# A change to a kernel

A Trainium2 kernel in raw Bass. Each change is traced through the code before it is run; then its result is given, and at the end why.

## The inputs

From the reference program:

~~~python
kernel_name = 'mk_dlrm_tower_d1_rec_r8_bd6c0c'
~~~

The reference program's inputs, by name, type and shape:

~~~text
dense_ctx: float32 [2048, 16]
ids: int32 [2048, 40]
tbl_0: float32 [1250, 32]
tbl_1: float32 [125000, 32]
tbl_2: float32 [125000, 32]
tbl_3: float32 [1000, 32]
tbl_4: float32 [1250, 32]
tbl_5: float32 [12500, 32]
tbl_6: float32 [12500, 32]
tbl_7: float32 [12500, 32]
tbl_8: float32 [1250, 32]
tbl_9: float32 [1250, 32]
tbl_10: float32 [12500, 32]
tbl_11: float32 [125000, 32]
tbl_12: float32 [1250, 32]
tbl_13: float32 [1000, 32]
tbl_14: float32 [1250, 32]
tbl_15: float32 [1250, 32]
tbl_16: float32 [125000, 32]
tbl_17: float32 [1000, 32]
tbl_18: float32 [1250, 32]
tbl_19: float32 [12500, 32]
tbl_20: float32 [12500, 32]
tbl_21: float32 [1000, 32]
tbl_22: float32 [12500, 32]
tbl_23: float32 [12500, 32]
tbl_24: float32 [1000, 32]
tbl_25: float32 [1250, 32]
tbl_26: float32 [1000, 32]
tbl_27: float32 [12500, 32]
tbl_28: float32 [12500, 32]
tbl_29: float32 [1250, 32]
tbl_30: float32 [12500, 32]
tbl_31: float32 [1000, 32]
tbl_32: float32 [125000, 32]
tbl_33: float32 [1250, 32]
tbl_34: float32 [1000, 32]
tbl_35: float32 [1000, 32]
tbl_36: float32 [1250, 32]
tbl_37: float32 [1250, 32]
tbl_38: float32 [1250, 32]
tbl_39: float32 [1000, 32]
W_top1: float32 [796, 512]
b_top1: float32 [512]
W_top2: float32 [512, 256]
b_top2: float32 [256]
W_top3: float32 [256, 1]
L0_rec_W: float32 [780, 32, 32]
~~~

## The kernel

This version passes the check below. Lines that stand in the diff are not repeated here, as marked.

~~~python
from contextlib import ExitStack
import numpy as np
import concourse.bass as bass
from concourse import mybir
B, F, D = 2048, 40, 32
P = 128
NB = 256
G = B // NB
T = NB // P
FC = P // D
C = F // FC
PARTS = 4
NCTX = 16
N1, N2 = 512, 256
M1, M2 = N1 // P, N2 // P
UNITS = [(ci, cj) for cj in range(C) for ci in range(cj + 1)]
NU = len(UNITS)
START = [c * (c + 1) // 2 for c in range(C + 1)]
UPB = 8
NZ = (NU + 1 + UPB - 1) // UPB
SLOTS = 5
SPLITS = 5
TILES = 2 * C + FC * (NU - C)
# ... lines 24 to 33 stand in the diff
    full = u - cj
    return 2 * cj + q if ci == cj else 2 * C + FC * full + q
def split_of(u):
    return tile_of(u, 0) // (FC * SU)
def fields_of(u, q, s):
    ci, cj = UNITS[u]
    if ci == cj:
        return FC * cj + (s + 1 + q) % FC, FC * cj + s
    return FC * ci + q, FC * cj + s
# ... lines 43 to 56 stand in the diff
        def ps(name, shape, dt):
# ... lines 58 to 75 stand in the diff
        ctx_t = sb("ctx_t", [P, NB], F32)
        w1_s = sb("w1_s", [P, NZ, N1], F32)
        w2_s = sb("w2_s", [P, M1, N2], F32)
        w3_s = sb("w3_s", [P, M2], F32)
        b1_s = sb("b1_s", [P, M1], F32)
        b2_s = sb("b2_s", [P, M2], F32)
        h1 = sb("h1", [P, M1, NB], F32)
        h2 = sb("h2", [P, M2, NB], F32)
        y_s = sb("y_s", [1, NB], F32)
# ... lines 85 to 93 stand in the diff
        gathered = [sem(f"gathered{s}") for s in range(SLOTS)]
# ... lines 95 to 107 stand in the diff
        y_ready = sem("y_ready")
        multiplied = sem("multiplied")
        reduced = sem("reduced")
        ctx_added = sem("ctx_added")
        z_copied = sem("z_copied")
        ctx_loaded = sem("ctx_loaded")
# ... lines 114 to 120 stand in the diff
                pool.wait_ge(ids_ready[c], g * 16 + 16)
                if not first or c >= SLOTS:
                    pool.wait_ge(transposed, g * C + (c - SLOTS + 1))
                pool.sem_inc(chunk_begun, 1)
                for t in range(T):
                    for f in range(FC):
                        k = t * FC + f
                        pool.indirect_dma_start(
                            out=rows[:, slot, t, f * D:(f + 1) * D], out_offset=None,
                            in_=tables[FC * c + f],
                            in_offset=bass.IndirectOffsetOnAxis(ap=idx[:, c, k:k + 1], axis=0),
                        ).then_inc(gathered[slot], 16)
        def gathered_value(g, c):
            per = 16 * T * FC
            return g * (per * C // SLOTS) + per * (c // SLOTS + 1)
        @block.gpsimd
        def _(pool):
            gather_group(pool, 0, True)
            with pool.Fori(1, G) as g:
                gather_group(pool, g, False)
        @block.sync
# ... lines 142 to 155 stand in the diff
                sp.wait_ge(gathered[c % SLOTS], gathered_value(g, c))
                sp.dma_start(idx[:, c, :], ids[:, bass.ds(g + 1, 1), c, :].rearrange("p a k -> p (a k)")).then_inc(ids_ready[c], 16)
            def load_ctx(g):
                sp.dma_start(ctx_t[0:NCTX, :], ctx[:, bass.ds(g * NB, NB)]).then_inc(ctx_loaded, 16)
# ... lines 160 to 178 stand in the diff
            sp.dma_start(w3_s[:, :], w3).then_inc(mlp_weights, 16)
            sp.dma_start(b1_s[:, :], b1).then_inc(mlp_weights, 16)
            sp.dma_start(b2_s[:, :], b2).then_inc(mlp_weights, 16)
            for c in range(C // 2, C):
                reload_ids(0, c)
            with sp.Fori(1, G - 1) as g:
                sp.wait_ge(ctx_added, g)
                load_ctx(g)
                for c in range(C // 2):
                    reload_ids(g, c)
                store_y(g - 1, bank_x_uses(g) + Y_USES)
                for c in range(C // 2, C):
                    reload_ids(g, c)
# ... lines 192 to 222 stand in the diff
            if ci == 0:
                v.wait_ge(stack_ready, g * C + (cj + 1))
            v.wait_ge(y_ready, g * NU + (p + 1))
            if p >= 2:
                v.wait_ge(reduced, g * NU + (p - 1))
            elif p == 0 and not first:
                v.wait_ge(reduced, g * NU)
            nc.vector.tensor_tensor(
# ... lines 231 to 278 stand in the diff
                a.wait_ge(multiplied, g * NU + START[c - SLOTS + 1])
            elif not young:
                a.wait_ge(multiplied, g * NU - NU + START[c + C - SLOTS + 1])
            nc.scalar.activation(x_chunk[:, c % SLOTS, :], p_x[:, 0:NB], ACT.Copy).then_inc(bank_x_read, 1)
            if not young:
# ... lines 284 to 295 stand in the diff
                nc.scalar.activation(h1[:, i, :], p_x[:, 0:NB], ACT.Relu,
                                     bias=b1_s[:, i:i + 1]).then_inc(bank_x_read, 1)
            elif i < M1 + M2:
                m = i - M1
                nc.scalar.activation(h2[:, m, :], p_x[:, 0:NB], ACT.Relu,
                                     bias=b2_s[:, m:m + 1]).then_inc(bank_x_read, 1)
            else:
# ... lines 303 to 340 stand in the diff
            scalar_group(a, G - 1, last=True)
            for i in range(PIECES):
                piece_out(a, G - 1, i, False)
        def transpose_chunk(t, n, c, bank_uses, young):
            t.wait_ge(x_low, n + 1)
            if not (young and c == 0):
                t.wait_ge(stack_ready, n)
                t.wait_ge(bank_x_read, bank_uses)
# ... lines 349 to 359 stand in the diff
                t.wait_ge(stack_ready, g * C + (cj + 1))
            if first and (p == 0 or split_of(p) > max(split_of(u) for u in range(p))):
                t.wait_ge(s_placed[split_of(p)], N_PLACED)
            if p >= 2:
                t.wait_ge(multiplied, g * NU + (p - 1))
            elif p == 0 and not first:
                t.wait_ge(multiplied, g * NU)
            for q in range(n_tiles(p)):
# ... lines 368 to 383 stand in the diff
            if m == 0 and k >= 2:
                t.wait_ge(z_copied, g * NZ + (k - 1))
            elif p == 0 and not first:
                t.wait_ge(z_copied, g * NZ)
            t.wait_ge(multiplied, g * NU + (p + 1))
            for q in range(n_tiles(p)):
                begin = not any(n_tiles(u) > q for u in range(UPB * k, p))
                end = k < NZ - 1 and not any(n_tiles(u) > q for u in range(p + 1, UPB * (k + 1)))
                last = nc.tensor.matmul(p_z[D * q:D * q + D, k % 2, 0:NB], sel_s[:, m, :],
                                        prod[:, p % 2, q, :], start=begin, stop=end)
            last.then_inc(reduced, 1)
        def add_ctx(t, g):
            t.wait_ge(ctx_loaded, g * 16 + 16)
            for q in range(FC):
                last = nc.tensor.matmul(p_z[D * q:D * q + D, (NZ - 1) % 2, 0:NB], selc_s[:, q, :], ctx_t[:, :],
                                        start=False, stop=True)
            last.then_inc(ctx_added, 1)
        def dense_piece(t, g, i, bank_uses):
            if i == 0:
                t.wait_ge(z_copied, g * NZ + NZ)
            t.wait_ge(bank_x_read, bank_uses)
            if i < M1:
                for k in range(NZ):
                    last = nc.tensor.matmul(p_x[:, 0:NB], w1_s[:, k, i * P:(i + 1) * P], z[:, k, :],
                                            start=k == 0, stop=k == NZ - 1)
            elif i < M1 + M2:
                m = i - M1
                for k in range(M1):
                    last = nc.tensor.matmul(p_x[:, 0:NB], w2_s[:, k, m * P:(m + 1) * P], h1[:, k, :],
                                            start=k == 0, stop=k == M1 - 1)
            else:
                for k in range(M2):
                    last = nc.tensor.matmul(p_x[0:1, 0:NB], w3_s[:, k:k + 1], h2[:, k, :],
                                            start=k == 0, stop=k == M2 - 1)
            last.then_inc(piece_done, 1)
# ... lines 419 to 430 stand in the diff
                interact(t, g, p, first)
            reduce(t, g, NU - 2, first)
            reduce(t, g, NU - 1, first)
            add_ctx(t, g)
# ... lines 435 to 446 stand in the diff
            t.wait_ge(mlp_weights, 16 * 5)
            with t.Fori(1, G - 1) as g:
                tensor_group(t, g)
            uses = tensor_group(t, G - 1, last=True)
            for i in range(PIECES):
                dense_piece(t, G - 1, i, uses + i)
def _layouts():
    pair_of = {}
    for i in range(F):
        for j in range(i + 1, F):
            pair_of[i, j] = pair_of[j, i] = len(pair_of) // 2
    tile_pairs = np.zeros((TILES, FC), np.int64)
    z_pair = np.full(NZ * P, -1, np.int64)
    seen = set()
    for u in range(NU):
        for q in range(n_tiles(u)):
            for s in range(FC):
                pair = pair_of[fields_of(u, q, s)]
                tile_pairs[tile_of(u, q), s] = pair
                if pair not in seen:
                    seen.add(pair)
                    z_pair[(u // UPB) * P + D * q + FC * (u % UPB) + s] = pair
    for r in range(NCTX):
        z_pair[(NU // UPB) * P + D * (r // FC) + FC * (NU % UPB) + r % FC] = F * (F - 1) // 2 + r
    sel = np.zeros((P, UPB, D), np.float32)
    for s in range(FC):
        for m in range(UPB):
            sel[D * s:D * s + D, m, FC * m + s] = 1
# ... lines 475 to 485 stand in the diff
    w = w.reshape(CU, FC, FC, D, D)
    w1 = np.zeros((NZ * P, N1), np.float32)
    w1[z_pair >= 0] = a["W_top1"][z_pair[z_pair >= 0]]
    arrays = {
        "ids_in": ids,
        "ctx_in": a["dense_ctx"].T,
        "w_in": w.transpose(1, 3, 0, 2, 4).reshape(P, CU, P),
        "wt_in": w.transpose(1, 4, 0, 2, 3).reshape(P, CU, P),
        "w1_in": w1.reshape(NZ, P, N1).transpose(1, 0, 2),
        "b1_in": a["b_top1"].reshape(M1, P).T,
        "w2_in": a["W_top2"].reshape(M1, P, N2).transpose(1, 0, 2),
        "b2_in": a["b_top2"].reshape(M2, P).T,
# ... lines 498 to 503 stand in the diff
    arrays = {k: np.ascontiguousarray(v) for k, v in {**arrays, **tables}.items()}
    nc = bacc.Bacc("TRN2", target_bir_lowering=False, num_devices=1)
    aps = {k: nc.dram_tensor(k, v.shape, mybir.dt.from_np(v.dtype), kind="ExternalInput").ap()
# ... lines 507 to 513 stand in the diff
~~~

## The check

Each version is built for the chip and then run in the instruction-level simulator with its race detector on. The run must end, and the outputs must be finite and agree with the reference within bounds. A version can fail by a data race, a semaphore race, a deadlock, NaN or inf, wrong values, a read of memory that it has not written, or a refusal by the build. The simulator fills memory that was never written with NaN and refuses most reads of bytes that still belong to an earlier tile.

## Change 1, to the kernel above

~~~diff
--- before.py
+++ after.py
@@ -24,10 +24,18 @@
 CU = TILES // FC
 SU = CU // SPLITS
 PIECES = M1 + M2 + 1
-F32, BF16, I32, U32 = mybir.dt.float32, mybir.dt.bfloat16, mybir.dt.int32, mybir.dt.uint32
+NS = 16
+EXPONENT = 0x7F800000
+TINY = 2.0 ** -60
+X_EXP, S_EXP = 13, 12
+F32, F16, BF16 = mybir.dt.float32, mybir.dt.float16, mybir.dt.bfloat16
+I32, U32 = mybir.dt.int32, mybir.dt.uint32
+AX = mybir.AxisListType
 ALU, ACT = mybir.AluOpType, mybir.ActivationFunctionType
-LEAD_H, LEAD_R, LEAD_L, LEAD_T = 6, 5, 4, 3
-PIECE_AT = {1: 0, 2: 1, 4: 2, 5: 3, 6: 4, 8: 5, 9: 6}
+LEAD_S, LEAD_L, LEAD_T = 6, 4, 3
+PIECE_AT = {1: 0, 2: 1, 4: 2, 5: 3, 9: 4, 10: 5, 11: 6}
+TURN_AT = {UPB * k + 6: k for k in range(NZ - 1)} | {49: NZ - 1}
+UNDO_AT = {UPB * k + 8 - (k > 0): k for k in range(NZ - 1)} | {50: NZ - 1}
 SPLIT_AT = {-6: 0, -5: 1, 1: 2, 7: 3, 18: 4}
 def tile_of(u, q):
     ci, cj = UNITS[u]
@@ -43,14 +51,21 @@
 def n_tiles(u):
     return 2 if UNITS[u][0] == UNITS[u][1] else FC
 EARLY = sum(START[c] < LEAD_T for c in range(C))
-Y_USES = PIECES + sum(0 <= START[c] - LEAD_T <= max(PIECE_AT) for c in range(C))
-def bank_x_uses(g):
-    return g * (C + PIECES) + (EARLY - PIECES)
 def chunks_at(p, lead):
     own = [(c, False) for c in range(C) if START[c] - lead == p]
     nxt = [(c, True) for c in range(C) if START[c] - lead + NU == p]
     return own + nxt
-def build(nc, ids, ctx, w, wt, w1, b1, w2, b2, w3, sel, selc, eyef, tables, out):
+def bank_x_steps(p, first=False, last=False):
+    steps = [("chunk", c, nxt) for c, nxt in chunks_at(p, LEAD_T) if not (nxt and last)]
+    steps += [("turn", TURN_AT[p], False)] if p in TURN_AT else []
+    steps += [("undo", UNDO_AT[p], False)] if p in UNDO_AT else []
+    steps += [("dense", PIECE_AT[p], False)] if p in PIECE_AT and not first else []
+    return steps
+USES = sum(len(bank_x_steps(p)) for p in range(NU))
+Y_USES = sum(len(bank_x_steps(p)) for p in range(max(PIECE_AT) + 1))
+def bank_x_uses(g):
+    return g * USES + (EARLY - PIECES)
+def build(nc, ids, ctx, w, wt, w1, b1, w2, b2, w3, sel, selc, sel_undo, undo_rows, eyef, tables, out):
     with ExitStack() as stack:
         def sb(name, shape, dt):
             return stack.enter_context(nc.sbuf_tensor(name, shape, dt))
@@ -58,18 +73,30 @@
             return stack.enter_context(nc.psum_tensor(name, shape, dt))
         def sem(name):
             return stack.enter_context(nc.semaphore(name))
-        s_first = sb("s_first", [P, TILES, P], BF16)
-        s_second = sb("s_second", [P, TILES, P], BF16)
-        w_sum = sb("w_sum", [P, SU, P], F32)
-        w_swapped = sb("w_swapped", [P, SU, P], F32)
-        s_h = sb("s_h", [P, 2, SU, P], BF16)
-        s_m = sb("s_m", [P, 2, SU, P], BF16)
-        s_l = sb("s_l", [P, 2, SU, P], BF16)
+        s_parts = sb("s_parts", [P, TILES, P], F16)
+        w_sum = sb("w_sum", [P, CU, P], F32)
+        w_swapped = sb("w_swapped", [P, CU, P], F32)
+        s_h = sb("s_h", [P, 2, SU, P], F16)
+        s_l = sb("s_l", [P, 2, SU, P], F16)
+        w_max = sb("w_max", [P, SPLITS + 1], F32)
+        w_max_all = sb("w_max_all", [1, 3], F32)
+        ones = sb("ones", [1, P], F32)
+        s_power = sb("s_power", [P, 1], F32)
+        s_scale = sb("s_scale", [P, 1], F32)
+        undo_rows_s = sb("undo_rows_s", [NS, 2], F32)
+        undo_scale = sb("undo_scale", [NS, 1], F32)
+        sel_undo_f = sb("sel_undo_f", [NS, NZ, P], F32)
+        sel_undo_s = sb("sel_undo_s", [NS, NZ, P], BF16)
+        x_max = sb("x_max", [P, 2, T], F32)
+        x_clamped = sb("x_clamped", [P, 2, T], F32)
+        x_power = sb("x_power", [P, T, NS], F32)
+        x_scale = sb("x_scale", [P, 2, T], F32)
+        powers_t = sb("powers_t", [NS, NB], BF16)
+        undo = sb("undo", [P, 2, NB], F32)
         idx = sb("idx", [P, C, T * FC], I32)
         rows = sb("rows", [P, SLOTS, T, P], F32)
-        parts = sb("parts", [P, 2, T * FC, PARTS, D], BF16)
-        rest = sb("rest", [P, 2, T * FC, D], F32)
-        x_stack = sb("x_stack", [P, F, NB], BF16)
+        parts = sb("parts", [P, 2, T, PARTS, P], F16)
+        x_stack = sb("x_stack", [P, F, NB], F16)
         x_chunk = sb("x_chunk", [P, SLOTS, NB], F32)
         prod = sb("prod", [P, 2, FC, NB], F32)
         z = sb("z", [P, NZ, NB], F32)
@@ -85,9 +112,9 @@
         sel_s = sb("sel_s", [P, UPB, D], F32)
         selc_s = sb("selc_s", [P, FC, D], F32)
         eye_f = sb("eye_f", [P, P], F32)
-        eye_b = sb("eye_b", [P, P], BF16)
+        eye_h = sb("eye_h", [P, P], F16)
         p_y = ps("p_y", [P, 2, FC, NB], F32)
-        p_stack = ps("p_stack", [P, FC, NB], BF16)
+        p_stack = ps("p_stack", [P, FC, NB], F16)
         p_x = ps("p_x", [P, 512], F32)
         p_z = ps("p_z", [P, 2, 512], F32)
         ids_ready = [sem(f"ids_ready{c}") for c in range(C)]
@@ -95,13 +122,19 @@
         chunk_begun = sem("chunk_begun")
         consts = sem("consts")
         mlp_weights = sem("mlp_weights")
-        w_loaded = sem("w_loaded")
-        s_summed, s_high, s_rest, s_mid, s_parts = (sem(n) for n in
-                                                    ("s_summed", "s_high", "s_rest", "s_mid", "s_parts"))
+        w_loaded = [sem(f"w_loaded{k}") for k in range(SPLITS)]
+        wt_loaded = [sem(f"wt_loaded{k}") for k in range(SPLITS)]
+        w_maxed, w_turned, w_power_known, s_power_out, s_scaled = (
+            sem(n) for n in ("w_maxed", "w_turned", "w_power_known", "s_power_out", "s_scaled"))
+        s_summed, s_high, s_low = (sem(n) for n in ("s_summed", "s_high", "s_low"))
+        vector_step = sem("vector_step")
         s_placed = [sem(f"s_placed{k}") for k in range(SPLITS)]
         zeroed = sem("zeroed")
         eye_cast = sem("eye_cast")
-        x_high, x_rest, x_mid, x_low = (sem(n) for n in ("x_high", "x_rest", "x_mid", "x_low"))
+        x_maxed, x_scaled, x_high, x_low = (sem(n) for n in ("x_maxed", "x_scaled", "x_high", "x_low"))
+        x_clamp, x_powered = sem("x_clamp"), sem("x_powered")
+        turned, powers_copied, undo_made, undo_copied, undo_cast = (
+            sem(n) for n in ("turned", "powers_copied", "undo_made", "undo_copied", "undo_cast"))
         transposed = sem("transposed")
         stack_ready = sem("stack_ready")
         bank_x_read = sem("bank_x_read")
@@ -114,7 +147,7 @@
         piece_done = sem("piece_done")
         y_stored = sem("y_stored")
         block = stack.enter_context(nc.Block())
-        N_PLACED = 16 * 6 * FC
+        N_PLACED = 16 * PARTS * FC
         def gather_group(pool, g, first):
             for c in range(C):
                 slot = c % SLOTS
@@ -142,14 +175,10 @@
         def _(sp):
             for c in range(C):
                 sp.dma_start(idx[:, c, :], ids[:, 0, c, :]).then_inc(ids_ready[c], 16)
-            def load_w(k):
-                sp.dma_start(w_sum[:, :, :], w[:, k * SU:(k + 1) * SU, :]).then_inc(w_loaded, 16)
-                sp.dma_start(w_swapped[:, :, :], wt[:, k * SU:(k + 1) * SU, :]).then_inc(w_loaded, 16)
             def place(k):
                 for q in range(FC):
-                    for dst, row, src in ((s_first, 0, s_h), (s_first, 1, s_h), (s_first, 2, s_h),
-                                          (s_first, 3, s_m), (s_second, 0, s_l), (s_second, 1, s_m)):
-                        tiles = dst[D * row:D * row + D, FC * SU * k:FC * SU * (k + 1), :]
+                    for row, src in enumerate((s_h, s_h, s_l, s_l)):
+                        tiles = s_parts[D * row:D * row + D, FC * SU * k:FC * SU * (k + 1), :]
                         sp.dma_start(tiles.rearrange("p (u q) n -> p u q n", q=FC)[:, :, q, :],
                                      src[D * q:D * q + D, k % 2, :, :]).then_inc(s_placed[k], 16)
             def reload_ids(g, c):
@@ -160,19 +189,24 @@
             def store_y(g, uses):
                 sp.wait_ge(bank_x_read, uses)
                 sp.dma_start(out[:, bass.ds(g * NB, NB)], y_s[:, :]).then_inc(y_stored, 16)
-            load_w(0)
+            for k in range(SPLITS):
+                sp.dma_start(w_sum[:, k * SU:(k + 1) * SU, :],
+                             w[:, k * SU:(k + 1) * SU, :]).then_inc(w_loaded[k], 16)
             sp.dma_start(eye_f[:, :], eyef).then_inc(consts, 16)
             sp.dma_start(sel_s[:, :, :], sel).then_inc(consts, 16)
             sp.dma_start(selc_s[:, :, :], selc).then_inc(consts, 16)
+            sp.dma_start(sel_undo_f[:, :, :], sel_undo).then_inc(consts, 16)
+            sp.dma_start(undo_rows_s[:, :], undo_rows).then_inc(consts, 16)
+            for k in range(SPLITS):
+                sp.dma_start(w_swapped[:, k * SU:(k + 1) * SU, :],
+                             wt[:, k * SU:(k + 1) * SU, :]).then_inc(wt_loaded[k], 16)
             sp.wait_ge(zeroed, 1)
             load_ctx(0)
             for k in range(SPLITS):
-                sp.wait_ge(s_parts, k + 1)
-                if k + 1 < SPLITS:
-                    load_w(k + 1)
                 if k == SPLITS - 1:
                     for c in range(C // 2):
                         reload_ids(0, c)
+                sp.wait_ge(s_low, k + 1)
                 place(k)
             sp.dma_start(w1_s[:, :, :], w1).then_inc(mlp_weights, 16)
             sp.dma_start(w2_s[:, :, :], w2).then_inc(mlp_weights, 16)
@@ -192,31 +226,82 @@
             sp.wait_ge(ctx_added, G - 1)
             load_ctx(G - 1)
             store_y(G - 2, bank_x_uses(G - 1) + Y_USES)
-            store_y(G - 1, G * (C + PIECES))
+            store_y(G - 1, G * USES)
             sp.wait_ge(y_stored, 16 * G)
+        steps = [0]
+        def in_turn(v, instruction):
+            steps[0] += 1
+            instruction.then_inc(vector_step, 1)
+            v.wait_ge(vector_step, steps[0])
+        def s_scale_step(v):
+            for k in range(SPLITS):
+                v.wait_ge(w_loaded[k], 16)
+                in_turn(v, nc.vector.tensor_reduce(w_max[:, k:k + 1],
+                                                   w_sum[:, k * SU:(k + 1) * SU, :].rearrange("p t n -> p (t n)"),
+                                                   AX.X, ALU.max, apply_absolute_value=True))
+            nc.vector.tensor_reduce(w_max[:, SPLITS:SPLITS + 1], w_max[:, 0:SPLITS], AX.X,
+                                    ALU.max).then_inc(w_maxed, 1)
+            v.wait_ge(w_turned, 1)
+            in_turn(v, nc.vector.tensor_reduce(w_max_all[:, 0:1], p_z[0:1, 1, 0:P], AX.X, ALU.max))
+            in_turn(v, nc.vector.tensor_scalar(w_max_all[:, 1:2], w_max_all[:, 0:1], TINY, None, ALU.max))
+            nc.vector.tensor_scalar(w_max_all[:, 2:3].bitcast(I32), w_max_all[:, 1:2].bitcast(I32),
+                                    EXPONENT, None, ALU.bitwise_and).then_inc(w_power_known, 1)
+            v.wait_ge(s_power_out, 1)
+            in_turn(v, nc.vector.tensor_copy(s_power[:, :], p_z[:, 1, 256:257]))
+            nc.vector.tensor_scalar(s_scale[:, :].bitcast(I32), s_power[:, :].bitcast(I32), -1.0,
+                                    float((254 + S_EXP) << 23), ALU.mult, ALU.add).then_inc(s_scaled, 1)
+            v.wait_ge(consts, 16 * 5)
+            in_turn(v, nc.vector.scalar_tensor_tensor(undo_scale[:, :], undo_rows_s[:, 0:1], s_power[0:NS, 0:1],
+                                                      undo_rows_s[:, 1:2], ALU.mult, ALU.add))
+            nc.vector.tensor_scalar(sel_undo_s[:, :, :], sel_undo_f[:, :, :], undo_scale[:, 0:1], None,
+                                    ALU.mult).then_inc(undo_cast, 1)
         def split_s_vector(v, k):
-            nc.vector.memset(s_second[2 * D:P, FC * SU * k:FC * SU * (k + 1), :]
-                             .rearrange("p t n -> p (t n)").bitcast(U32), 0).then_inc(zeroed, 1)
-            v.wait_ge(w_loaded, 32 * (k + 1))
-            nc.vector.tensor_tensor(w_sum[:, :, :], w_sum[:, :, :], w_swapped[:, :, :],
+            piece = slice(k * SU, (k + 1) * SU)
+            v.wait_ge(wt_loaded[k], 16)
+            nc.vector.tensor_tensor(w_sum[:, piece, :], w_sum[:, piece, :], w_swapped[:, piece, :],
                                     ALU.add).then_inc(s_summed, 1)
             v.wait_ge(s_high, k + 1)
-            nc.vector.tensor_tensor(w_sum[:, :, :], w_sum[:, :, :], s_h[:, k % 2, :, :],
-                                    ALU.subtract).then_inc(s_rest, 1)
-            v.wait_ge(s_mid, k + 1)
             if k >= 2:
                 v.wait_ge(s_placed[k - 2], N_PLACED)
-            nc.vector.tensor_tensor(s_l[:, k % 2, :, :], w_sum[:, :, :], s_m[:, k % 2, :, :],
-                                    ALU.subtract).then_inc(s_parts, 1)
-        def x_rest_step(v, n, c):
+            nc.vector.scalar_tensor_tensor(
+                s_l[:, k % 2, :, :].rearrange("p t n -> p (t n)"),
+                w_sum[:, piece, :].rearrange("p t n -> p (t n)"), s_scale[:, 0:1],
+                s_h[:, k % 2, :, :].rearrange("p t n -> p (t n)"), ALU.mult, ALU.subtract).then_inc(s_low, 1)
+        def x_scale_step(v, g, n, c, young, turns):
+            v.wait_ge(gathered[c % SLOTS], gathered_value(g, c))
+            if not (young and c < 2):
+                v.wait_ge(x_low, n - 1)
+            nc.vector.tensor_reduce(x_max[:, c % 2, :], rows[:, c % SLOTS, :, :], AX.X, ALU.max,
+                                    apply_absolute_value=True).then_inc(x_maxed, 1)
+            v.wait_ge(x_maxed, n + 1)
+            nc.vector.tensor_scalar(x_clamped[:, c % 2, :], x_max[:, c % 2, :], TINY, None,
+                                    ALU.max).then_inc(x_clamp, 1)
+            v.wait_ge(x_clamp, n + 1)
+            if turns is not None:
+                v.wait_ge(turned, turns)
+            nc.vector.tensor_scalar(x_power[:, :, c].bitcast(I32), x_clamped[:, c % 2, :].bitcast(I32),
+                                    EXPONENT, None, ALU.bitwise_and).then_inc(x_powered, 1)
+            v.wait_ge(x_powered, n + 1)
+            nc.vector.tensor_scalar(x_scale[:, c % 2, :].bitcast(I32), x_power[:, :, c].bitcast(I32), -1.0,
+                                    float((254 + X_EXP) << 23), ALU.mult, ALU.add).then_inc(x_scaled, 1)
+        def x_low_step(v, n, c):
             v.wait_ge(x_high, n + 1)
-            nc.vector.tensor_tensor(rest[:, c % 2, :, :],
-                                    rows[:, c % SLOTS, :, :].rearrange("p t (f d) -> p (t f) d", f=FC),
-                                    parts[:, c % 2, :, 0, :], ALU.subtract).then_inc(x_rest, 1)
-        def x_low_step(v, n, c):
-            v.wait_ge(x_mid, n + 1)
-            nc.vector.tensor_tensor(parts[:, c % 2, :, 2, :], rest[:, c % 2, :, :], parts[:, c % 2, :, 1, :],
-                                    ALU.subtract).then_inc(x_low, 1)
+            for t in range(T):
+                last = nc.vector.scalar_tensor_tensor(
+                    parts[:, c % 2, t, 1:PARTS:2, :],
+                    rows[:, c % SLOTS, t, :].unsqueeze(1).broadcast_to([P, 2, P]), x_scale[:, c % 2, t:t + 1],
+                    parts[:, c % 2, t, 0:PARTS:2, :], ALU.mult, ALU.subtract)
+            last.then_inc(x_low, 1)
+        def z_out(v, g, k, first):
+            v.wait_ge(undo_copied, g * NZ + (k + 1))
+            if k < NZ - 1:
+                v.wait_ge(reduced, g * NU + UPB * (k + 1))
+            else:
+                v.wait_ge(ctx_added, g + 1)
+            if k == 0 and not first:
+                v.wait_ge(piece_done, g * PIECES - PIECES + M1)
+            nc.vector.tensor_tensor(z[:, k, :], p_z[:, k % 2, 0:NB], undo[:, k % 2, :],
+                                    ALU.mult).then_inc(z_copied, 1)
         def product(v, g, p, first):
             ci, cj = UNITS[p]
             nt = n_tiles(p)
@@ -231,48 +316,58 @@
                 prod[:, p % 2, 0:nt, :], p_y[:, p % 2, 0:nt, :],
                 x_chunk[:, cj % SLOTS, :].unsqueeze(1).broadcast_to([P, nt, NB]),
                 ALU.mult).then_inc(multiplied, 1)
-        def vector_prepare(v, g, p, last):
+        def turns_before(g, p):
+            k = sum(at < p for at in TURN_AT)
+            return g * NZ + k if k or not isinstance(g, int) or g else None
+        def vector_prepare(v, g, p, first, last):
             for c, nxt in chunks_at(p, LEAD_L):
                 if not (nxt and last):
                     x_low_step(v, (g + 1) * C + c if nxt else g * C + c, c)
-            for c, nxt in chunks_at(p, LEAD_R):
+            for c, nxt in chunks_at(p, LEAD_S):
                 if not (nxt and last):
-                    x_rest_step(v, (g + 1) * C + c if nxt else g * C + c, c)
+                    gg = g + 1 if nxt else g
+                    x_scale_step(v, gg, gg * C + c, c, first and not nxt, turns_before(g, p))
         def vector_group(v, g, first=False, last=False):
             for p in range(NU):
                 if first and p in SPLIT_AT:
                     split_s_vector(v, SPLIT_AT[p])
-                vector_prepare(v, g, p, last)
+                vector_prepare(v, g, p, first, last)
                 product(v, g, p, first)
+                if p % UPB == 1 and p > UPB:
+                    z_out(v, g, p // UPB - 1, first)
+            z_out(v, g, NZ - 1, first)
         @block.vector
         def _(v):
             nc.vector.memset(ctx_t[:, :], 0.0).then_inc(zeroed, 1)
-            for p in range(-LEAD_H, 0):
+            nc.vector.memset(x_power[:, :, :], 1.0).then_inc(zeroed, 1)
+            nc.vector.memset(ones[:, :], 1.0).then_inc(zeroed, 1)
+            v.wait_ge(zeroed, 3)
+            s_scale_step(v)
+            for p in range(-LEAD_S, 0):
                 if p in SPLIT_AT:
                     split_s_vector(v, SPLIT_AT[p])
-                vector_prepare(v, 0, p, False)
+                vector_prepare(v, 0, p, True, False)
             vector_group(v, 0, first=True)
             with v.Fori(1, G - 1) as g:
                 vector_group(v, g)
             vector_group(v, G - 1, last=True)
         def split_s_scalar(a, k):
             a.wait_ge(s_summed, k + 1)
+            if k == 0:
+                a.wait_ge(s_scaled, 1)
             if k >= 2:
                 a.wait_ge(s_placed[k - 2], N_PLACED)
-            nc.scalar.activation(s_h[:, k % 2, :, :], w_sum[:, :, :], ACT.Copy).then_inc(s_high, 1)
-            a.wait_ge(s_rest, k + 1)
-            nc.scalar.activation(s_m[:, k % 2, :, :], w_sum[:, :, :], ACT.Copy).then_inc(s_mid, 1)
-        def x_high_step(a, g, n, c, young):
-            a.wait_ge(gathered[c % SLOTS], gathered_value(g, c))
+            nc.scalar.activation(s_h[:, k % 2, :, :], w_sum[:, k * SU:(k + 1) * SU, :], ACT.Copy,
+                                 scale=s_scale[:, 0:1]).then_inc(s_high, 1)
+        def x_high_step(a, n, c, young):
+            a.wait_ge(x_scaled, n + 1)
             if not (young and c < 2):
                 a.wait_ge(transposed, n - 1)
-            nc.scalar.activation(
-                parts[:, c % 2, :, 0:PARTS:PARTS - 1, :],
-                rows[:, c % SLOTS, :, :].rearrange("p t (f d) -> p (t f) d", f=FC)
-                .unsqueeze(2).broadcast_to([P, T * FC, 2, D]), ACT.Copy).then_inc(x_high, 1)
-        def x_mid_step(a, n, c):
-            a.wait_ge(x_rest, n + 1)
-            nc.scalar.activation(parts[:, c % 2, :, 1, :], rest[:, c % 2, :, :], ACT.Copy).then_inc(x_mid, 1)
+            for t in range(T):
+                last = nc.scalar.activation(parts[:, c % 2, t, 0:PARTS:2, :],
+                                            rows[:, c % SLOTS, t, :].unsqueeze(1).broadcast_to([P, 2, P]),
+                                            ACT.Copy, scale=x_scale[:, c % 2, t:t + 1])
+            last.then_inc(x_high, 1)
         def transposed_out(a, g, n, c, young):
             a.wait_ge(transposed, n + 1)
             if c >= SLOTS:
@@ -284,12 +379,14 @@
                 a.wait_ge(y_ready, g * NU - NU + START[C - 1] + c + 1)
             nc.scalar.activation(x_stack[:, FC * c:FC * (c + 1), :], p_stack[:, :, :],
                                  ACT.Copy).then_inc(stack_ready, 1)
-        def z_out(a, g, k):
-            if k < NZ - 1:
-                a.wait_ge(reduced, g * NU + UPB * (k + 1))
-            else:
-                a.wait_ge(ctx_added, g + 1)
-            nc.scalar.activation(z[:, k, :], p_z[:, k % 2, 0:NB], ACT.Copy).then_inc(z_copied, 1)
+        def powers_out(a, g, k):
+            a.wait_ge(turned, g * NZ + (k + 1))
+            nc.scalar.activation(powers_t[:, :], p_x[0:NS, 0:NB], ACT.Copy).then_inc(bank_x_read, 1)
+        def undo_out(a, g, k, first):
+            a.wait_ge(undo_made, g * NZ + (k + 1))
+            if not (first and k < 2):
+                a.wait_ge(z_copied, g * NZ + (k - 1))
+            nc.scalar.activation(undo[:, k % 2, :], p_x[:, 0:NB], ACT.Copy).then_inc(bank_x_read, 1)
         def piece_out(a, g, i, young):
             a.wait_ge(piece_done, g * PIECES + (i + 1))
             if i < M1:
@@ -303,38 +400,28 @@
                 if not young:
                     a.wait_ge(y_stored, g * 16)
                 nc.scalar.activation(y_s[:, :], p_x[0:1, 0:NB], ACT.Copy).then_inc(bank_x_read, 1)
-        def scalar_prepare(a, g, p, first, last):
-            for c, nxt in chunks_at(p, LEAD_T):
-                if not (nxt and last):
-                    gg = g + 1 if nxt else g
-                    transposed_out(a, gg, gg * C + c, c, first and not nxt)
-            for c, nxt in chunks_at(p, LEAD_R):
-                if not (nxt and last):
-                    x_mid_step(a, (g + 1) * C + c if nxt else g * C + c, c)
-            for c, nxt in chunks_at(p, LEAD_H):
-                if not (nxt and last):
-                    gg = g + 1 if nxt else g
-                    x_high_step(a, gg, gg * C + c, c, first and not nxt)
-        def scalar_group(a, g, first=False, last=False, second=False):
-            for p in range(NU):
+        def scalar_group(a, g, first=False, last=False, positions=range(NU)):
+            for p in positions:
                 if first and p in SPLIT_AT:
                     split_s_scalar(a, SPLIT_AT[p])
-                scalar_prepare(a, g, p, first, last)
-                if not first and p in PIECE_AT:
-                    piece_out(a, g - 1, PIECE_AT[p], False)
-                for k in range(NZ - 1):
-                    if p == UPB * k + UPB + 1:
-                        z_out(a, g, k)
-            z_out(a, g, NZ - 1)
+                for kind, i, nxt in bank_x_steps(p, first, last):
+                    if kind == "chunk":
+                        gg = g + 1 if nxt else g
+                        transposed_out(a, gg, gg * C + i, i, first and not nxt)
+                    elif kind == "turn":
+                        powers_out(a, g, i)
+                    elif kind == "undo":
+                        undo_out(a, g, i, first)
+                    else:
+                        piece_out(a, g - 1, i, False)
+                for c, nxt in chunks_at(p, LEAD_S):
+                    if not (nxt and last):
+                        x_high_step(a, (g + 1) * C + c if nxt else g * C + c, c, first and not nxt)
         @block.scalar
         def _(a):
-            a.wait_ge(consts, 48)
-            nc.scalar.activation(eye_b[:, :], eye_f[:, :], ACT.Copy).then_inc(eye_cast, 1)
-            for p in range(-LEAD_H, 0):
-                if p in SPLIT_AT:
-                    split_s_scalar(a, SPLIT_AT[p])
-                scalar_prepare(a, 0, p, True, False)
-            scalar_group(a, 0, first=True)
+            a.wait_ge(consts, 16 * 5)
+            nc.scalar.activation(eye_h[:, :], eye_f[:, :], ACT.Copy).then_inc(eye_cast, 1)
+            scalar_group(a, 0, first=True, positions=range(-LEAD_S, NU))
             a.wait_ge(mlp_weights, 16 * 5)
             with a.Fori(1, G - 1) as g:
                 scalar_group(a, g)
@@ -349,11 +436,23 @@
             for s in range(T):
                 for f in range(FC):
                     nc.tensor.transpose(p_stack[:, f, s * P:(s + 1) * P],
-                                        parts[:, c % 2, s * FC + f, :, :].rearrange("p a d -> p (a d)"),
-                                        eye_b[:, :])
+                                        parts[:, c % 2, s, :, f * D:(f + 1) * D], eye_h[:, :])
             for s in range(T):
                 last = nc.tensor.transpose(p_x[:, s * P:(s + 1) * P], rows[:, c % SLOTS, s, :], eye_f[:, :])
             last.then_inc(transposed, 1)
+        def turn_powers(t, g, p, bank_uses):
+            done = sum(START[c] - LEAD_S <= p for c in range(C))
+            early = sum(START[c] - LEAD_S + NU <= p for c in range(C))
+            t.wait_ge(x_powered, g * C + (done + early))
+            t.wait_ge(bank_x_read, bank_uses)
+            for s in range(T):
+                last = nc.tensor.matmul(p_x[0:NS, s * P:(s + 1) * P], x_power[:, s, :], eye_f[:, :],
+                                        start=True, stop=True)
+            last.then_inc(turned, 1)
+        def lay_out_undo(t, k, bank_uses):
+            t.wait_ge(bank_x_read, bank_uses)
+            nc.tensor.matmul(p_x[:, 0:NB], sel_undo_s[:, k, :], powers_t[:, :],
+                             start=True, stop=True).then_inc(undo_made, 1)
         def interact(t, g, p, first):
             ci, cj = UNITS[p]
             if ci == 0:
@@ -368,16 +467,13 @@
                 tile = tile_of(p, q)
                 if ci != cj:
                     x_i = x_stack[:, FC * ci + q, :]
-                    nc.tensor.matmul(p_y[:, p % 2, q, :], s_first[:, tile, :], x_i, start=True, stop=False)
-                    last = nc.tensor.matmul(p_y[:, p % 2, q, :], s_second[:, tile, :], x_i,
-                                            start=False, stop=True)
+                    last = nc.tensor.matmul(p_y[:, p % 2, q, :], s_parts[:, tile, :], x_i,
+                                            start=True, stop=True)
                 else:
-                    for weights, begin in ((s_first, True), (s_second, False)):
-                        for s in range(FC):
-                            x_i = x_stack[:, fields_of(p, q, s)[0], :]
-                            last = nc.tensor.matmul(p_y[D * s:D * s + D, p % 2, q, :],
-                                                    weights[:, tile, D * s:D * s + D], x_i,
-                                                    start=begin, stop=not begin)
+                    for s in range(FC):
+                        x_i = x_stack[:, fields_of(p, q, s)[0], :]
+                        last = nc.tensor.matmul(p_y[D * s:D * s + D, p % 2, q, :],
+                                                s_parts[:, tile, D * s:D * s + D], x_i, start=True, stop=True)
             last.then_inc(y_ready, 1)
         def reduce(t, g, p, first):
             k, m = p // UPB, p % UPB
@@ -419,12 +515,15 @@
         def tensor_group(t, g, first=False, last=False):
             uses = EARLY if first else bank_x_uses(g)
             for p in range(NU):
-                for c, nxt in chunks_at(p, LEAD_T):
-                    if not (nxt and last):
-                        transpose_chunk(t, (g + 1) * C + c if nxt else g * C + c, c, uses, False)
-                        uses = uses + 1
-                if not first and p in PIECE_AT:
-                    dense_piece(t, g - 1, PIECE_AT[p], uses)
+                for kind, i, nxt in bank_x_steps(p, first, last):
+                    if kind == "chunk":
+                        transpose_chunk(t, (g + 1) * C + i if nxt else g * C + i, i, uses, False)
+                    elif kind == "turn":
+                        turn_powers(t, g, p, uses)
+                    elif kind == "undo":
+                        lay_out_undo(t, i, uses)
+                    else:
+                        dense_piece(t, g - 1, i, uses)
                     uses = uses + 1
                 if p >= 2:
                     reduce(t, g, p - 2, first)
@@ -435,12 +534,18 @@
             return uses
         @block.tensor
         def _(t):
-            t.wait_ge(consts, 48)
+            t.wait_ge(consts, 16 * 5)
+            t.wait_ge(w_maxed, 1)
+            nc.tensor.matmul(p_z[0:1, 1, 0:P], w_max[:, SPLITS:SPLITS + 1], eye_f[:, :],
+                             start=True, stop=True).then_inc(w_turned, 1)
+            t.wait_ge(w_power_known, 1)
+            nc.tensor.matmul(p_z[:, 1, 256:257], ones[:, :], w_max_all[:, 2:3],
+                             start=True, stop=True).then_inc(s_power_out, 1)
             t.wait_ge(eye_cast, 1)
-            t.wait_ge(zeroed, 2)
+            t.wait_ge(undo_cast, 1)
             uses = 0
-            for p in range(-LEAD_H, 0):
-                for c, _nxt in chunks_at(p, LEAD_T):
+            for p in range(-LEAD_S, 0):
+                for _kind, c, _nxt in bank_x_steps(p, first=True):
                     transpose_chunk(t, c, c, uses, True)
                     uses += 1
             tensor_group(t, 0, first=True)
@@ -475,11 +580,20 @@
     selc = np.zeros((P, FC, D), np.float32)
     for r in range(NCTX):
         selc[r, r // FC, FC * (NU % UPB) + r % FC] = 1
-    return tile_pairs, z_pair, sel, selc
+    sel_undo = np.zeros((NS, NZ, P), np.float32)
+    for u in range(NU):
+        for q in range(FC):
+            first = D * q + FC * (u % UPB)
+            sel_undo[UNITS[u][0], u // UPB, first:first + FC] = 1
+            sel_undo[C, NU // UPB, D * q + FC * (NU % UPB):D * q + FC * (NU % UPB) + FC] = 1
+    undo_rows = np.zeros((NS, 2), np.float32)
+    undo_rows[:C, 0] = 2.0 ** -(X_EXP + S_EXP)
+    undo_rows[C:, 1] = 1
+    return tile_pairs, z_pair, sel, selc, sel_undo, undo_rows
 def kernel(**inputs):
     import concourse.bacc as bacc
     from concourse.bass_utils import run_bass_kernel_spmd
-    tile_pairs, z_pair, sel, selc = _layouts()
+    tile_pairs, z_pair, sel, selc, sel_undo, undo_rows = _layouts()
     a = {k: np.asarray(v) for k, v in inputs.items()}
     ids = a["ids"].reshape(G, T, P, C, FC).transpose(2, 0, 3, 1, 4).reshape(P, G, C, T * FC)
     w = a["L0_rec_W"][tile_pairs]
@@ -498,6 +612,8 @@
         "w3_in": a["W_top3"].reshape(M2, P).T,
         "sel_in": sel,
         "selc_in": selc,
+        "sel_undo_in": sel_undo,
+        "undo_rows_in": undo_rows,
         "eye_in": np.eye(P, dtype=np.float32),
     }
     tables = {f"table{f}_in": a[f"tbl_{f}"] for f in range(F)}
@@ -507,7 +623,8 @@
            for k, v in arrays.items()}
     out = nc.dram_tensor("y_out", (1, B), F32, kind="ExternalOutput").ap()
     build(nc, aps["ids_in"], aps["ctx_in"], aps["w_in"], aps["wt_in"], aps["w1_in"], aps["b1_in"],
-          aps["w2_in"], aps["b2_in"], aps["w3_in"], aps["sel_in"], aps["selc_in"], aps["eye_in"],
+          aps["w2_in"], aps["b2_in"], aps["w3_in"], aps["sel_in"], aps["selc_in"], aps["sel_undo_in"],
+          aps["undo_rows_in"], aps["eye_in"],
           [aps[f"table{f}_in"] for f in range(F)], out)
     r = run_bass_kernel_spmd(nc, [arrays], core_ids=[0])
     return r.results[0]["y_out"].reshape(B, 1)
~~~

### Trace

1. Hunks in order.
- Constants: LEAD_S=6, LEAD_L=4, LEAD_T=3, new PIECE_AT, TURN_AT, UNDO_AT.
- Use counting: `bank_x_steps`, USES, Y_USES, `bank_x_uses`.
- Buffers: fp16 `s_parts`, `parts`, `x_stack`, full-size `w_sum` and `w_swapped`, and new maxima, powers, scales and `undo`.
- PSUM: `p_stack` becomes F16.
- Semaphores: `w_loaded[k]`, `wt_loaded[k]`, `x_maxed`, `x_clamp`, `x_powered`, `turned`, `powers_copied`, `undo_made`, `undo_copied`, `undo_cast` and others.
- Sync queue: loads, `place` with four rows, waits on `s_low`, new `store_y` counts.
- Vector: `s_scale_step`, `x_scale_step`, `x_low_step`, and `z_out` moved here.
- Scalar: `powers_out`, `undo_out`, one step list; its `z_out` removed.
- Tensor: `turn_powers`, `lay_out_undo`, single-pass `interact`, a startup reduction in `p_z` bank 1.
- Host: `sel_undo`, `undo_rows`.

2. Sizes. C=10, NU=55, NZ=7, TILES=200, CU=50, SU=10, G=8. `s_parts` takes 51200 bytes where two tensors took 102400. `w_sum` and `w_swapped` take 25600 each, against 5120 each before. The remaining additions are a few KiB (`sel_undo_f` 3584, `undo` 2048), so SBUF use falls. PSUM is 4+1+1+2 banks, which is 8. Space is no obstacle.

3. Are the `p_x` use counts right? Chunk steps sit at START[c]-3: -3, -2, 0, 3, 7, 12, 18, 25, 33, 42, and next-group ones at 52 and 53. A full group has 10 chunks, 7 turns, 7 undos and 7 pieces, so USES=31. Group 0 gives 2+24=26 uses, and `bank_x_uses(1)`=31-5=26. The last group starts at 212, adds 29 to reach 241, and seven final pieces bring it to 248 = G*USES. Y_USES covers p=0..11: 3 chunks, 1 turn, 1 undo and 7 pieces, 12 in all. Tensor and scalar walk the same list, so `t.wait_ge(bank_x_read, bank_uses)` protects each overwrite of the bank.

4. Startup. Sync loads `w_loaded[0..4]`, five constants (80) and `wt_loaded`. Vector reduces into `w_max`, separating dependent operations with `in_turn`, and raises `w_maxed`. Tensor transposes the column into `p_z[0:1, 1, 0:P]`; vector waits `w_turned`, makes the power and raises `w_power_known`. Tensor broadcasts to column 256, and vector copies after `s_power_out`. Each bank access is bracketed by a semaphore, and tensor enters its main work only after `undo_cast`. Each GpSimd or DMA operand stays out of PSUM. `sp.wait_ge(zeroed, 1)`: the first increment comes from the `ctx_t` memset, and the Trainium skill's PSUM page states that VectorE's queue is strict FIFO, so that memset comes first.

5. Are the scales right? `EXPONENT` masks to e<<23, and (254+12)<<23 minus that is a multiple of 2^23 whose quotient needs at most nine bits, exact in the fp32 ALU. TINY keeps e at 67 or more, so the result stays below 2^31. The scaled W maximum is under 2^13 and a sum of two under 2^14; scaled x is under 2^14. Both fit fp16. The undo factor 2^-25 times the powers of S and x_i cancels both, and x_j stays unscaled. Row C of `sel_undo` with `undo_rows[C:, 1] = 1` gives factor 1 to the context rows. The arithmetic holds.

6. Split pieces: vector raises `s_summed`, scalar waits it and `s_scaled` and writes `s_h`, vector waits `s_high` and writes `s_l`, sync waits `s_low`. Reuse of slot k%2 waits `s_placed[k - 2]` at 16*4*4=256, and `place` issues 16 DMAs per split. There is no cycle there.

7. Powers path in group 0. Chunk 4 is scaled at p=4, making `x_powered`=5. At p=6 `turn_powers` computes done=5 and early=0, so it waits 5 and is met. `powers_out` waits `turned`>=1, writes `powers_t` and raises `bank_x_read`. At p=8 `lay_out_undo` waits the use count, which covers that copy, and raises `undo_made`. `undo_out` waits `undo_made`>=1, writes `undo[:, 0, :]` and ends `.then_inc(bank_x_read, 1)`.

8. Who tells vector that `undo` is ready? `z_out` opens with `v.wait_ge(undo_copied, g * NZ + (k + 1))`. The increments in the new scalar code are: `powers_out` raises `bank_x_read`; `undo_out` raises `bank_x_read`; chunks raise `bank_x_read` and `stack_ready`; pieces raise `bank_x_read`. The tensor side raises `turned` and `undo_made`. `undo_copied` appears in its declaration and in that wait, and nowhere else. Could an unseen line raise it? The kernel's omitted ranges are all covered by the hunks, and the hunk holding `undo_out` counts out: 3 context lines, 8 added, 3 context lines, equal to its stated 14. No increment exists.

9. Follow it. Vector reaches p=9 in group 0, issues the product, then `p % UPB == 1 and p > UPB` holds and it calls `z_out(v, 0, 0, True)`. It waits for `undo_copied`>=1 while the value stays 0. Product 10 is never issued, so `multiplied` stops at 10. Tensor `interact` at p=12 waits `multiplied`>=11 and stops; scalar then waits on later tensor or vector work. Sync waits for `ctx_added`. Nothing else can move vector.

10. Remaining places. In the last group, `turn_powers` at p=49 has done=10 and early=1 (START[0]-6+55=49), so it waits `x_powered`>=7*10+11=81. `x_scale_step` skips next-group chunks when `last`, so the total is G*C=80. That wait could not be met either; it lies far beyond the first stop. In the earlier groups the same early count orders the column-0 rewrite at p=49 before the turn, and chunk 1 at p=50 waits for seven turns.

11. Data order before the stop: `x_scale_step` rewrites `x_max` and its companions after `x_low`>=n-1; `parts[c%2]` is rewritten after `transposed`>=n-1; `rows` slots are regathered only after `transposed`, which follows `x_low`. No unordered pair shows up in the work up to p=9, and new operands such as the `p_z` by `undo` product use only one PSUM tensor input.

12. Weighing. The missing `undo_copied` increment is met on every schedule, in group 0, before any output is stored. The 81-against-80 wait is a second stall of the same class. No earlier refusal, race or bad value was found. The forecast is a hang, with vector stuck in the first `z_out`.

Verdict before the run: it deadlocks (chance of passing: 3 in 100).

### Result

The version was refused by the build.

~~~text
AssertionError: matmul: the stationary operand (lhsT) lowers to [[2048, 128], [128, 4], [1, 32]], which must be a [K, M] pattern with exactly one free dimension (got 3 dims including the partition dim); slice or rearrange lhsT so its free dims merge (the compiler back end: "RHS AP can only have one free dimension")
  line 625, in kernel: build(nc, aps["ids_in"], aps["ctx_in"], aps["w_in"], aps["wt_in"], aps["w1_in"], aps["b1_in"],
  line 535, in build: @block.tensor
  line 549, in _: transpose_chunk(t, c, c, uses, True)
  line 438, in transpose_chunk: nc.tensor.transpose(p_stack[:, f, s * P:(s + 1) * P],
~~~

## Trying a fix

The build refuses `parts[:, c % 2, s, :, f * D:(f + 1) * D]`, the stationary operand in `transpose_chunk`. The change declared `parts` as `[P, 2, T, PARTS, P]`: 2*2*4*128 = 2048 elements per partition. One field is therefore four runs of 32, 128 apart, exactly `[[2048, 128], [128, 4], [1, 32]]`, and cannot merge. A repair must put a field's four parts side by side; restoring that order in `parts` keeps one transpose per field, where splitting the transpose would need four. Both writers must follow. Steps 8 and 10 name two stalls behind it: `undo_copied` is never raised, and the last group's turn asks 81 of 80. `z_out` can wait for `undo_out`'s own `bank_x_read` count, and the last turn must drop `early`.

~~~diff
--- before.py
+++ after.py
@@ -66,4 +66,7 @@
 def bank_x_uses(g):
     return g * USES + (EARLY - PIECES)
+def undo_uses(g, k, first):
+    order = [(kind, i) for p in range(NU) for kind, i, _nxt in bank_x_steps(p, first)]
+    return (EARLY if first else bank_x_uses(g)) + (order.index(("undo", k)) + 1)
 def build(nc, ids, ctx, w, wt, w1, b1, w2, b2, w3, sel, selc, sel_undo, undo_rows, eyef, tables, out):
     with ExitStack() as stack:
@@ -96,5 +99,5 @@
         idx = sb("idx", [P, C, T * FC], I32)
         rows = sb("rows", [P, SLOTS, T, P], F32)
-        parts = sb("parts", [P, 2, T, PARTS, P], F16)
+        parts = sb("parts", [P, 2, T * FC, PARTS, D], F16)
         x_stack = sb("x_stack", [P, F, NB], F16)
         x_chunk = sb("x_chunk", [P, SLOTS, NB], F32)
@@ -134,6 +137,5 @@
         x_maxed, x_scaled, x_high, x_low = (sem(n) for n in ("x_maxed", "x_scaled", "x_high", "x_low"))
         x_clamp, x_powered = sem("x_clamp"), sem("x_powered")
-        turned, powers_copied, undo_made, undo_copied, undo_cast = (
-            sem(n) for n in ("turned", "powers_copied", "undo_made", "undo_copied", "undo_cast"))
+        turned, undo_made, undo_cast = (sem(n) for n in ("turned", "undo_made", "undo_cast"))
         transposed = sem("transposed")
         stack_ready = sem("stack_ready")
@@ -288,11 +290,12 @@
             v.wait_ge(x_high, n + 1)
             for t in range(T):
-                last = nc.vector.scalar_tensor_tensor(
-                    parts[:, c % 2, t, 1:PARTS:2, :],
-                    rows[:, c % SLOTS, t, :].unsqueeze(1).broadcast_to([P, 2, P]), x_scale[:, c % 2, t:t + 1],
-                    parts[:, c % 2, t, 0:PARTS:2, :], ALU.mult, ALU.subtract)
+                for high in range(0, PARTS, 2):
+                    last = nc.vector.scalar_tensor_tensor(
+                        parts[:, c % 2, t * FC:(t + 1) * FC, high + 1, :],
+                        rows[:, c % SLOTS, t, :].rearrange("p (f d) -> p f d", f=FC), x_scale[:, c % 2, t:t + 1],
+                        parts[:, c % 2, t * FC:(t + 1) * FC, high, :], ALU.mult, ALU.subtract)
             last.then_inc(x_low, 1)
         def z_out(v, g, k, first):
-            v.wait_ge(undo_copied, g * NZ + (k + 1))
+            v.wait_ge(bank_x_read, undo_uses(g, k, first))
             if k < NZ - 1:
                 v.wait_ge(reduced, g * NU + UPB * (k + 1))
@@ -365,6 +368,7 @@
                 a.wait_ge(transposed, n - 1)
             for t in range(T):
-                last = nc.scalar.activation(parts[:, c % 2, t, 0:PARTS:2, :],
-                                            rows[:, c % SLOTS, t, :].unsqueeze(1).broadcast_to([P, 2, P]),
+                last = nc.scalar.activation(parts[:, c % 2, t * FC:(t + 1) * FC, 0:PARTS:2, :],
+                                            rows[:, c % SLOTS, t, :].rearrange("p (f d) -> p f d", f=FC)
+                                            .unsqueeze(2).broadcast_to([P, FC, 2, D]),
                                             ACT.Copy, scale=x_scale[:, c % 2, t:t + 1])
             last.then_inc(x_high, 1)
@@ -437,11 +441,12 @@
                 for f in range(FC):
                     nc.tensor.transpose(p_stack[:, f, s * P:(s + 1) * P],
-                                        parts[:, c % 2, s, :, f * D:(f + 1) * D], eye_h[:, :])
+                                        parts[:, c % 2, s * FC + f, :, :].rearrange("p a d -> p (a d)"),
+                                        eye_h[:, :])
             for s in range(T):
                 last = nc.tensor.transpose(p_x[:, s * P:(s + 1) * P], rows[:, c % SLOTS, s, :], eye_f[:, :])
             last.then_inc(transposed, 1)
-        def turn_powers(t, g, p, bank_uses):
+        def turn_powers(t, g, p, bank_uses, last_group):
             done = sum(START[c] - LEAD_S <= p for c in range(C))
-            early = sum(START[c] - LEAD_S + NU <= p for c in range(C))
+            early = 0 if last_group else sum(START[c] - LEAD_S + NU <= p for c in range(C))
             t.wait_ge(x_powered, g * C + (done + early))
             t.wait_ge(bank_x_read, bank_uses)
@@ -520,5 +525,5 @@
                         transpose_chunk(t, (g + 1) * C + i if nxt else g * C + i, i, uses, False)
                     elif kind == "turn":
-                        turn_powers(t, g, p, uses)
+                        turn_powers(t, g, p, uses, last)
                     elif kind == "undo":
                         lay_out_undo(t, i, uses)
~~~

Each field becomes one run of 128 elements, so the transpose operand has a single free dimension, and `parts` keeps its size. Scalar alone raises `bank_x_read`, in list order, so the new wait in `z_out` counts exactly through its undo copy; the last turn then asks 80 of 80. The new risk is the split subtraction: four instructions per chunk signal once, on the last. Numerical bounds and scale arithmetic remain untested, because the refusal stopped the build before simulation. Chance of passing: 72 in 100.

The patched version passed the check.

The pass confirms the new operand: each field's four parts are one run of 128. Neither the `undo_copied` nor the `early` repair was tested alone, so the run does not prove either stall. The patch, not run on a chip, cures the fault for the check and keeps the change's four parts and single-pass `interact`. It gives up the joint subtraction: four instructions per chunk instead of two. Putting the parts side by side was a choice, not the only repair: the four transposes that the try names would each take a slice with one free dimension. No other printed place needs mending.

## Why change 1 failed

The deciding rule is in the message: outside the DoubleRow modes, a matrix instruction's stationary operand may have only one free dimension, so where a slice keeps two, they must merge: the outer step must equal the inner count times the inner step. Before the change, `PARTS` and `D` were adjacent and `.rearrange("p a d -> p (a d)")` merged them. The two stalls mended beside it follow another rule: a wait needs as many increments as it asks for, from instructions that can still run.

On a chip. The build refuses this version, so no program exists and nothing reaches a chip.

The trace in hindsight. No step visited the new transpose operand. Step 1's tensor line omits `transpose_chunk`, and step 11 said of new operands only that they use one PSUM tensor input, naming just the `p_z` by `undo` product; step 12 then stated that no earlier refusal was found. The removed `.rearrange` beside the new slice was the sign to stop at.

Step 9 misnames tensor's stop. At p=12 chunk 5's `transpose_chunk` comes before both `reduce` and `interact`; it needs `x_low` at 6, and that step sits at vector p=11, never reached. `reduce` for unit 10 would also wait for `multiplied` at 11 before `interact`. Step 9 also misplaces sync: it would stop before any `ctx_added` wait, at `sp.wait_ge(s_low, k + 1)` with k=4, because `SPLIT_AT` puts split 4 at vector p=18, which is never reached.

Step 8's list of the scalar code's increments leaves out `s_high`, `x_high` and `eye_cast`; none of them is `undo_copied`, so its conclusion stands. The missing `undo_copied` increment of step 8 and the 81-against-80 wait of step 10 hold by the printed code but were not run. The patched version has neither: `z_out` waits on `bank_x_read` through `undo_uses`, and `early` is 0 for the last group.

To carry over. When a change re-lays a buffer that feeds a matmul or transpose as its stationary operand, write out the operand's steps and counts and check that its free dimensions merge into one, before tracing any semaphore.
